# A change to a kernel

A Trainium2 kernel in raw Bass. Each change is traced through the code before it is run; then its result is given, and at the end why.

## The inputs

From the reference program:

~~~python
kernel_name = 'mk_xattn_ffn_d2_seqx_r8_e7f5ba'
~~~

The reference program's inputs, by name, type and shape:

~~~text
x: float32 [16, 128, 256]
ctx_2048: float32 [16, 128, 256]
mask_Bx1x2048_fk1: float32 [16, 1, 256]
L0_xattn_ssm_kernel: float32 [16, 256]
L0_xattn_D: float32 [16]
L0_ffn_gate_w: float32 [1024, 256]
L0_ffn_gate_b: float32 [1024]
L0_ffn_val_w: float32 [1024, 256]
L0_ffn_val_b: float32 [1024]
L0_ffn_out_w: float32 [256, 1024]
L0_ffn_out_b: float32 [256]
L1_xattn_Wq: float32 [128, 128]
L1_xattn_bq: float32 [128]
L1_xattn_Wk: float32 [128, 128]
L1_xattn_bk: float32 [128]
L1_xattn_Wv: float32 [128, 128]
L1_xattn_bv: float32 [128]
L1_ffn_Wc: float32 [512, 256]
L1_ffn_temperature: float32 []
L1_ffn_genes: float32 [512, 32]
L1_ffn_Wd: float32 [256, 32]
L1_ffn_Wu: float32 [256, 32]
L1_ffn_norm_w: float32 [256]
L1_ffn_scale: float32 []
~~~

## The kernel

This version passes the check below. Parts that the changes do not touch are left out, as marked.

~~~python
from contextlib import ExitStack
import concourse.bass as bass
from concourse import mybir
F32 = mybir.dt.float32
BF16 = mybir.dt.bfloat16
U32 = mybir.dt.uint32
ALU = mybir.AluOpType
ACT = mybir.ActivationFunctionType
AX = mybir.AxisListType
P = 128
MAGIC = 12582912.0
LN_EPS = 1e-5
# ... lines 13 to 26 left out
def build(nc, a, out):
    B, C, L = a["x"].shape
    H, HD = a["ssm"].shape[0], C // a["ssm"].shape[0]
    HID = a["gate_w"].shape[0]
    G, GD = a["genes"].shape
    KL, KH, KG = L // P, HID // P, G // P
# ... lines 33 to 43 left out
    assert C == P and L == 2 * P and HD == 8 and K_ALL <= HALF and KG * GD == P
# ... lines 45 to 50 left out
    with ExitStack() as ctx:
# ... lines 52 to 55 left out
        pairs = [ctx.enter_context(nc.psum_tensor(f"pair{i}", [P, 1024], F32)) for i in range(2)]
        banks = [pair[:, 512 * i:512 * (i + 1)] for pair in pairs for i in range(2)]
        banks += [ctx.enter_context(nc.psum_tensor(f"bank{i}", [P, 512], F32)) for i in range(4, 8)]
        ident = sb("ident", [P, P])
        ident16 = sb("ident16", [P, P], BF16)
        half_neg = sb("half_neg", [P, 16])
        wgvT = sb("wgvT", [P, KL, 2 * HID], BF16)
        woT = sb("woT", [P, KH, L], BF16)
        wqkvT = sb("wqkvT", [P, 3, P])
        wcT = sb("wcT", [P, KL, G])
        wduT = sb("wduT", [P, 2 * L])
        genes = sb("genes", [P, KG, GD])
# ... lines 68 to 72 left out
        ones16 = sb("ones16", [P, P], BF16)
# ... lines 74 to 84 left out
        wdu_raw = sb("wdu_raw", [P, 2, 2, KG, GD])
# ... lines 86 to 127 left out
        def ring(n, tile, shape, dt=F32):
            return [inside(tile, shape, dt) for _ in range(n)]
# ... lines 130 to 138 left out
        den32 = [sb(f"den32_{k}", [P, 32]) for k in range(2)]
        x1 = ring(2, "ctx_all", [P, L])
        x1b = ring(2, "ctx_all", [P, L])
        xq = ring(2, "ctx_all", [P, L])
        xqT = inside("ctx_all", [P, KL, P], BF16)
        s6T = inside("ctx_all", [P, P], BF16)
        xn2 = inside("ctx_all", [P, L])
        hqT = inside("ctx_all", [P, KH, P], BF16)
        x2 = inside("ctx_all", [P, 6, L])
        selectors = inside("ctx_all", [P, 2, 4 * HD])
        tanh_g = inside("w_raw", [P, 512])
        val = ring(2, "w_raw", [P, 512])
        hid = inside("w_raw", [P, HID])
        QS = ring(3, "w_raw", [P, GRP, L], BF16)
        ctx_b += ring(NC - 2, "w_raw", [P, L])
        qk = inside("w_int0", [P, 2, L])
        qk_rest = inside("w_int0", [P, 2, L])
        qk_parts = [inside(f"w_int{k + 1}", [P, 3, 2, L], BF16) for k in range(2)]
        neg_max = inside("w_int1", [P, KL, H])
        nm_rest = inside("w_int1", [P, KL, H])
        nm_parts = inside("w_int1", [P, KL, 2, 3, GRP], BF16)
        nm_rows = inside("w_int2", [P, L], BF16)[0:6 * GRP, :]
        exprT = inside("w_int2", [P, P])
        probs = ring(4, "cT", [P, 2, L * KL])
        o_quad = [inside("qT", [P, 4, L]), kv_pair[:].rearrange("p k r j i -> p (k r j i)").rearrange("p (q l) -> p q l", l=L)]
        o_nat = ring(2, "qT", [P, L])
        o_den = ring(2, "qT", [P, L])
        x3 = ring(3, "qT", [P, L])
        xr = ring(3, "qT", [P, L])
        xrT = inside("qT", [P, KL, P])
        down = inside("qT", [P, L])
        logits = ring(2, "toep", [P, G])
        left = inside("toep", [P, G])
        e_all = inside("toep", [P, G])
        e_left = inside("toep", [P, G])
        w_top = inside("toep", [P, G])
        wT = inside("toep", [P, KG, P])
        dx = inside("toep", [P, L])
        dxu = inside("toep", [P, L])
        res = [sb(f"res{k}", [P, L]) for k in range(2)]
        best = sb("best", [P, TOPK])
        best_e = sb("best_e", [P, TOPK])
        made = {}
        def s(name):
            if name not in made:
                made[name] = ctx.enter_context(nc.semaphore(name))
            return made[name]
        (MEAN1, VAR1, RSTD1, NM1, MEAN2, VAR2, RSTD2, NM2, MEAN3, VAR3, RSTD3, NM3, QX, SX, SG, KAPPA, QH, RH, SH, SO,
         NB, WS, RS, R0) = range(24)
        def col(b, n, m=1):
            return st[:, b % 2, n:n + m]
        bank16 = [b[:].bitcast(BF16) for b in banks]
        M, SC, O, X5, X6, X7 = pairs[0], pairs[1], banks[4], banks[5], banks[6], banks[7]
        tops = [slice(HALF * j, HALF * j + K_MAX) for j in range(2)]
        stacks = [slice(HALF * j, HALF * j + K_ALL) for j in range(2)]
        turn5, turn6, turn7, turn_o = {}, {}, {}, {}
        LAST = B - 1
# ... lines 196 to 201 stand in the diff
        @block.tensor
        def _(pe):
            pe.wait_ge(s("ident_ready"), 1)
            pe.sem_inc(s("ident_ready"), -1)
            def sequence(n):
                kind, at = SEQUENCES[n]
                if kind == "x":
                    pe.wait_ge(s("xn_ready"), at + 1)
                    batches = [x_all[:, 2 * at + b, :] for b in range(2)]
                else:
                    pe.wait_ge(s("mirrored"), at + 1)
                    batches = [res[b][:] for b in range(2)]
                if n >= 2:
                    pe.wait_ge(s(f"seq_T{n % 2}_taken"), n // 2)
                for b in range(2):
                    for sh in range(KL):
                        to = (KL * b + sh) * P
                        mm = pe.transpose(banks[6 + n % 2][:, to:to + P], batches[b][:, sh * P:(sh + 1) * P], ident[:])
                mm.then_inc(s(f"seq_T{n % 2}_ready"), 1)
            def convolve(u):
                q, h = u // H, u % H
                pe.wait_ge(s("kv_ready"), u + 1)
                if u >= 2:
                    pe.wait_ge(s("conv_free"), u - 1)
                rhs = kv[u % 2].rearrange("p (s b) j i -> p s (b j i)", b=QB)
                bank, n = banks[2 + u % 2], QB * HD * HD
                for lh in range(KL):
                    for sh in range(lh + 1):
                        mm = pe.matmul(bank[:, lh * n:(lh + 1) * n], toep[:, h, (lh - sh) * P:(lh - sh + 1) * P],
                                       rhs[:, sh, :], start=(sh == 0), stop=(sh == lh))
                mm.then_inc(s("conv_ready"), 1)
            def later_convolve(m, j):
                u = H + PER * m + j
                if m >= 0 and u < UNITS:
                    convolve(u)
            def weights_T(n):
                pe.wait_ge(s("w_int_ready"), n + 1)
                for half in range(2):
                    if n:
                        pe.wait_ge(s("w_T_taken"), 2 * n + half - 1)
                    for m in range(8):
                        if n < 2:
                            at = (4 * half + m % 4) * L + (m // 4) * P
                        else:
                            at = (m % 2) * HID + (4 * half + m // 2) * P
                        mm = pe.transpose(bank16[half][:, m * P:(m + 1) * P], w_int[n][:, at:at + P], ident16[:])
                    mm.then_inc(s("w_T_ready"), 1)
            def in_weights(m, n):
                if m == 0:
                    weights_T(n)
            def out_weights(m):
                if m == 0:
                    weights_T(2)
            def projection_weights(m):
                if m != 0:
                    return
                pe.wait_ge(s("small_ready"), 1)
                pe.wait_ge(s("w_T_taken"), 6)
                for n in range(3):
                    pe.transpose(banks[0][:, n * P:(n + 1) * P], small_raw[:, n, :], ident[:])
                pe.wait_ge(s("mask_rows_in"), 16)
                for k in range(KL):
                    pe.transpose(banks[0][:, 3 * P + k * B:3 * P + (k + 1) * B], mask_rows[:, k * P:(k + 1) * P], ident[0:B, 0:B])
                for n in range(2):
                    for k in range(2):
                        mm = pe.transpose(banks[1][:, (2 * n + k) * P:(2 * n + k + 1) * P],
                                          wdu_raw[:, n, k].rearrange("p r g -> p (r g)"), ident[:])
                mm.then_inc(s("w_T_ready"), 1)
            def choice_weights(m):
                if m != 0:
                    return
                pe.wait_ge(s("w_T_taken"), 7)
                for dk in range(KL):
                    for k in range(KG):
                        mm = pe.transpose(banks[dk][:, k * P:(k + 1) * P], wc_raw[:, k, dk * P:(dk + 1) * P], ident[:])
                mm.then_inc(s("w_T_ready"), 1)
            for n in range(4):
                sequence(n)
            for u in range(H):
                if u in TOEP_AT:
                    pe.wait_ge(s(f"toep{TOEP_AT.index(u)}_in"), 16)
                convolve(u)
                if u == GAMMA_AT:
                    pe.wait_ge(s("ones_ready"), 1)
                    pe.wait_ge(s("abs_sum_ready"), 1)
                    pe.matmul(X5[:, 0:3], ones[:], abs_sum[:], start=True, stop=True).then_inc(s("gamma_sum_ready"), 1)
                if 2 <= u < 2 + len(SEQUENCES) - 4:
                    sequence(u + 2)
            def take5(*user):
                if turn5:
                    pe.wait_ge(s("x5_free"), len(turn5))
# ... lines 293 to 298 stand in the diff
                else:
                    pe.wait_ge(s("seq_T0_taken"), B // 2)
                turn6[user] = len(turn6) + 1
            def take7(*user):
                if turn7:
                    pe.wait_ge(s("x7_free"), len(turn7))
                else:
                    pe.wait_ge(s("seq_T1_taken"), B // 2)
                turn7[user] = len(turn7) + 1
            def take_o(*user):
                if turn_o:
                    pe.wait_ge(s("o_free"), len(turn_o))
                turn_o[user] = len(turn_o) + 1
            def transpose_y(b):
                if not live(b):
                    return
                pe.wait_ge(s("terms_summed"), H * (b // QB + 1))
                take7("y", b)
                for sh in range(KL):
                    mm = pe.transpose(X7[:, sh * P:(sh + 1) * P], yT[:, b // QB, sh, b % QB, :], ident[:])
                mm.then_inc(s("y_T_ready"), 1)
            def transpose_xq(b):
                if not live(b):
                    return
                pe.wait_ge(s("xq_ready"), b + 1)
                pe.wait_ge(s("s6_ready"), b + 1)
                take5("xq", b)
                for n in range(KL):
                    pe.transpose(X5[:, n * P:(n + 1) * P], xq[b % 2][:, n * P:(n + 1) * P], ident[:])
                pe.transpose(bank16[5][:, 2 * L:2 * L + P], s6[b % 2][:], ident16[:]).then_inc(s("xqT_filled"), 1)
            def ffn_in(bank, at):
                for k in range(KL):
                    pe.matmul(bank[:], xqT[:, k, :], wgvT[:, k, at:at + 512], start=(k == 0), stop=False)
                return pe.matmul(bank[:], s6T, b6[:, at:at + 512], start=False, stop=True)
            def gate(b, half):
                if not live(b):
                    return
                if b == 0 and half == 0:
                    pe.wait_ge(s("b6_loaded"), 16 * (2 * NT + 3))
                    pe.wait_ge(s("w_T_taken"), 4)
                take5("gate", b, half)
                ffn_in(X5, 512 * half).then_inc(s("gate_ready"), 1)
            def value(b, half):
                if not live(b):
                    return
                take6("value", b, half)
                ffn_in(X6, HID + 512 * half).then_inc(s("value_ready"), 1)
            def transpose_hidden(b):
                if not live(b):
                    return
                take5("hid", b)
                take6("hid", b)
                for half, bank in enumerate((X5, X6)):
                    pe.wait_ge(s("hq_ready"), 2 * b + half + 1)
                    for m in range(4):
                        n = 4 * half + m
                        mm = pe.transpose(bank[:, m * P:(m + 1) * P], hid[:, n * P:(n + 1) * P], ident[:])
                    mm.then_inc(s("hidT_filled"), 1)
            def ffn_product(b):
# ... lines 358 to 361 left out
                take5("ffn", b)
                for k in range(KH):
                    if k == KH // 2:
                        pe.wait_ge(s("x6_free"), turn6["hid", b])
                    mm = pe.matmul(X5[:, 0:L], hqT[:, k, :], woT[:, k, :], start=(k == 0), stop=(k == KH - 1))
# ... lines 367 to 377 left out
            def project_v(b):
# ... lines 379 to 384 left out
                take7("v", b)
                pe.matmul(X7[:, 0:KL * C], ones16[:], bv3[:].unsqueeze(1).broadcast_to([P, KL, C]), start=True, stop=False)
                for sh in range(KL):
                    cols = slice(sh * P, (sh + 1) * P)
                    mm = pe.matmul(X7[:, cols], ctx_b[b % NC][:, cols], wqkvT[:, 2, :], start=False, stop=(sh == KL - 1))
                mm.then_inc(s("v_bank_ready"), 1)
            def maxima(b, g):
                if not live(b):
                    return
                if b == 0 and g == 0:
                    pe.wait_ge(s("w_T_taken"), 8)
                if g == 0:
                    pe.wait_ge(s(f"qs{b % 3}_loaded"), 16 * 8 * (b // 3 + 1))
                if b or g:
                    pe.wait_ge(s("max_free"), GRP * b + g)
                for th in range(KL):
                    for j in range(2):
                        rows, at = tops[j], 2 * L * j + th * L
                        mm = pe.matmul(M[:, at:at + L], QS[b % 3][rows, g, th * P:(th + 1) * P], KS[b % 3][rows, g, :],
                                       start=True, stop=True)
                mm.then_inc(s("max_ready"), 1)
            def scores(b, g):
                if not live(b):
                    return
                if b == 0 and g == 0:
                    pe.wait_ge(s("conv_free"), UNITS)
                if g == 0:
                    pe.wait_ge(s(f"max_rows{b % 2}_loaded"), 32 * (b // 2 + 1))
                if b == LAST:
                    pe.wait_ge(s("max_free"), GRP * B)
                if b or g:
                    pe.wait_ge(s("scores_free"), GRP * b + (max(g - 1, 0) if b == LAST else g))
                for sh in range(KL):
                    for j in range(2):
                        rows, at = stacks[j], 2 * L * j + sh * L
                        mm = pe.matmul(score_bank(b, g)[:, at:at + L], KS[b % 3][rows, g, sh * P:(sh + 1) * P], QS[b % 3][rows, g, :],
                                       start=True, stop=True)
                mm.then_inc(s("scores_ready"), 1)
            def values(b, q):
                if not live(b):
                    return
                if q == 0:
                    pe.wait_ge(s("x7_free"), turn7["v", b])
                pe.wait_ge(s("scores_free"), GRP * b + 2 * q + 2)
                take_o("values", b, q)
                for sh in range(KL):
                    for jj in range(4):
                        mm = pe.matmul(O[32 * jj:32 * jj + 32, 0:L], v_aug[b % 2][:, sh, 4 * q + jj, :],
                                       probs[(2 * q + jj // 2) % 4][:, jj % 2, sh * L:(sh + 1) * L], start=(sh == 0), stop=(sh == 1))
                mm.then_inc(s("o_ready"), 1)
            def gather_attention(b, q):
                if b != LAST:
                    return
                if q == 0:
                    take6("attention", b)
                    pe.wait_ge(s("selectors_ready"), 2)
                pe.wait_ge(s("o_free"), turn_o["values", b, q])
                to = slice(32 * q, 32 * q + 32)
                pe.matmul(X6[to, L:2 * L], selectors[:, 1], o_quad[b % 2][:, q, :],
                          start=True, stop=True)
                pe.matmul(X6[to, 0:L], selectors[:, 0], o_quad[b % 2][:, q, :], start=True, stop=True
                          ).then_inc(s("attention_gathered"), 1)
# ... lines 447 to 456 stand in the diff
                pe.wait_ge(s("nm_parts_ready"), b + 1)
                take_o("maxima", b)
                for th in range(KL):
                    at = th * P
                    mm = pe.transpose(bank16[4][0:6 * GRP, at:at + P],
                                      nm_parts[:, th].rearrange("p j n g -> p (j n g)"), ident16[:])
                mm.then_inc(s("nm_T_ready"), 1)
            def transpose_xr(b):
# ... lines 465 to 503 stand in the diff
            for m in range(18):
                maxima(m - 7, 0)
                transpose_maxima(m - 8)
                gate(m - 2, 0)
                logits_product(m - 10)
                maxima(m - 7, 1)
                value(m - 2, 0)
                later_convolve(m - 2, 0)
                transpose_y(m)
                later_convolve(m - 2, 1)
                in_weights(m, 0)
                in_weights(m, 1)
                gate(m - 2, 1)
                scores(m - 8, 0)
                later_convolve(m - 2, 2)
                out_weights(m - 1)
                value(m - 2, 1)
                maxima(m - 7, 2)
                transpose_weights(m - 11)
                scores(m - 8, 1)
                later_convolve(m - 2, 3)
                project_qk(m - 5)
                projection_weights(m - 1)
                maxima(m - 7, 3)
                scores(m - 8, 2)
                transpose_xq(m - 1)
                later_convolve(m - 2, 4)
                values(m - 8, 0)
                scores(m - 8, 3)
                maxima(m - 7, 4)
                expressed(m - 11)
                scores(m - 8, 4)
                values(m - 8, 1)
                later_convolve(m - 2, 5)
                maxima(m - 7, 5)
                scores(m - 8, 5)
                down_up(m - 11)
                ffn_product(m - 3)
                scores(m - 8, 6)
                maxima(m - 7, 6)
                choice_weights(m - 2)
                later_convolve(m - 2, 6)
                values(m - 8, 2)
                scores(m - 8, 7)
                maxima(m - 7, 7)
                later_convolve(m - 2, 7)
                transpose_hidden(m - 2)
                transpose_xr(m - 9)
                values(m - 8, 3)
                project_v(m - 6)
            for m in range(18, B + 11):
                gate(m - 2, 0)
                maxima(m - 7, 0)
                transpose_maxima(m - 8)
                logits_product(m - 10)
                maxima(m - 7, 1)
# ... lines 560 to 574 left out
                expressed(m - 11)
# ... lines 576 to 580 left out
                down_up(m - 11)
# ... lines 582 to 597 left out
        def _(sp):
# ... lines 599 to 646 left out
            sp.dma_start(genes[:], a["genes"].rearrange("(k p) c -> p k c", p=P)).then_inc(s("genes_in"), 16)
# ... lines 648 to 677 left out
            def load_x(b):
                if not live(b):
                    return
                if b >= 2:
                    sp.wait_ge(s("x7_free"), turn7["y", b - 2])
# ... lines 683 to 739 left out
            def write_attention(b):
                if not live(b) or b == LAST:
# ... lines 742 to 749 left out
            def load_attention(b):
                if not live(b) or b == LAST:
# ... lines 752 to 761 left out
            def write_inverses(b):
                if not live(b) or b == LAST:
# ... lines 764 to 767 left out
            def spread_inverses(b):
                if not live(b) or b == LAST:
# ... lines 770 to 806 left out
        def _(pool):
            pool.memset(ident[:], 0.0)
# ... lines 809 to 812 left out
            for m in (ident, ident16):
# ... lines 814 to 838 left out
            def clear_operands():
# ... lines 840 to 843 left out
                pool.memset(ones16[:], 1.0)
# ... lines 845 to 930 left out
            def add_output_bias(b):
                if not live(b):
                    return
                pool.wait_ge(s("x7_free"), turn7["y", b])
                if b >= 2:
                    pool.wait_ge(s("x5_free"), turn5["ffn", b - 2])
# ... lines 937 to 961 left out
            def gate_times_value(b, half):
# ... lines 963 to 965 left out
                pool.wait_ge(s("x5_free"), turn5["gate", b, half])
# ... lines 967 to 998 left out
            def make_selectors(b):
                if b != LAST:
                    return
                by_head = ident[:].rearrange("p (j e) -> p j e", e=32)
# ... lines 1003 to 1005 left out
            def add_attention(b):
                if not live(b) or b == LAST:
# ... lines 1008 to 1013 left out
            def normalise_x3(b):
# ... lines 1015 to 1017 left out
                normalise(b, x3[b % 3], xr[b % 3], MEAN3, RSTD3, 1.0 + RMS_EPS, RMS_EPS * LN_EPS, 3, "xr_ready")
            def chosen_weights(b):
                if not live(b) or b == LAST:
# ... lines 1021 to 1024 left out
                pool.tensor_tensor(w_top, e_all, e_left, ALU.subtract).then_inc(s("w_ready"), 1)
            def down_times_xr(b):
                if not live(b) or b == LAST:
                    return
                pool.wait_ge(s("down_ready"), b + 1)
                if b >= 1:
                    pool.wait_ge(s("x7_free"), turn7["down_up", b - 1])
                pool.tensor_tensor(dx, down, xr[b % 3], ALU.mult).then_inc(s("dx_ready"), 1)
            def final_sum(b):
                if not live(b) or b == LAST:
                    return
                pool.wait_ge(s("x7_free"), turn7["down_up", b])
# ... lines 1037 to 1081 left out
        def _(act):
            def copy_query(n):
                i = SEQUENCES.index(("x", n))
                act.wait_ge(s(f"seq_T{i % 2}_ready"), i // 2 + 1)
                act.activation(qT[:, n // 2, :, 2 * n % QB:2 * n % QB + 2, :].rearrange("p s b c -> p b s c"),
                               banks[6 + i % 2][:].rearrange("p (b s c) -> p b s c", b=2, c=C), ACT.Copy
# ... lines 1088 to 1091 left out
            def mirror_context(n):
# ... lines 1093 to 1096 left out
                for b in range(2):
                    mm = act.activation(res[b][:].rearrange("p (k l) -> p k l", l=P),
                                        ctx_all[:, 2 * n + b, :].rearrange("p (k l) -> p k l", l=P)[:, :, ::-1], ACT.Copy)
# ... lines 1100 to 1123 left out
            def round_weights(n):
                act.activation(w_raw[:, n, :], w_raw[:, n, :], ACT.Copy, scale=inv_gammas[:, n:n + 1], bias=MAGIC)
# ... lines 1126 to 1128 left out
            def copy_weights(n):
                for half in range(2):
                    act.wait_ge(s("w_T_ready"), 2 * n + half + 1)
                    src = bank16[half][:, :].rearrange("p (k c) -> p k c", c=P)
                    if n < 2:
                        for dk in range(KL):
                            dst = wgvT[:, dk, HID * n + 512 * half:HID * n + 512 * (half + 1)]
                            mm = act.activation(dst.rearrange("p (k c) -> p k c", c=P), src[:, 4 * dk:4 * dk + 4, :], ACT.Copy)
                    else:
                        dst = woT[:, 4 * half:4 * half + 4, :].rearrange("p k (o c) -> p (k o) c", c=P)
                        mm = act.activation(dst, src, ACT.Copy)
# ... lines 1140 to 1143 left out
            def copy_projection_weights(m):
# ... lines 1145 to 1147 left out
                act.activation(wqkvT[:, 0, :], banks[0][:, 0:P], ACT.Copy, scale=QK_SCALE)
                act.activation(wqkvT[:, 1:3, :].rearrange("p n c -> p (n c)"), banks[0][:, P:3 * P], ACT.Copy)
                act.activation(mask_cols[:].rearrange("p k b -> p (k b)"), banks[0][:, 3 * P:3 * P + KL * B], ACT.Copy)
                act.wait_ge(s("clear_act"), 1)
                act.activation(wduT[:], banks[1][:], ACT.Copy).then_inc(s("w_T_taken"), 1)
            def copy_choice_weights(m):
# ... lines 1154 to 1156 left out
                for dk in range(KL):
                    mm = act.activation(wcT[:, dk, :], banks[dk][:], ACT.Copy, scale=norm_cols[:, dk:dk + 1])
# ... lines 1159 to 1174 left out
            def copy_xqT(b):
# ... lines 1176 to 1178 left out
                act.activation(xqT.rearrange("p k t -> p (k t)"), X5[:, 0:L], ACT.Copy, bias=-MAGIC)
                act.activation(s6T, bank16[5][:, 2 * L:2 * L + P], ACT.Copy).then_inc(s("x5_free"), 1)
            def tanh_gate(b, half):
                if not live(b):
                    return
                act.wait_ge(s("gate_ready"), 2 * b + half + 1)
                act.activation(tanh_g, X5[:], ACT.Tanh, scale=col(b, SG)).then_inc(s("tanh_ready"), 1)
            def copy_value(b, half):
                if not live(b):
                    return
                act.wait_ge(s("value_ready"), 2 * b + half + 1)
                if b >= 1:
                    act.wait_ge(s("hid_ready"), 2 * b + half - 1)
                act.activation(val[half], X6[:], ACT.Copy).then_inc(s("x6_free"), 1)
            def quantise_hidden(b):
                if not live(b):
                    return
                act.wait_ge(s("sh_ready"), b + 1)
                for half in range(2):
                    cols = slice(512 * half, 512 * (half + 1))
                    act.activation(hid[:, cols], hid[:, cols], ACT.Copy, scale=col(b, SH), bias=MAGIC
                                   ).then_inc(s("hq_ready"), 1)
            def copy_hidden_T(b, half):
                if not live(b):
                    return
                bank, free = ((X5, "x5_free"), (X6, "x6_free"))[half]
                act.wait_ge(s("hidT_filled"), 2 * b + half + 1)
                act.activation(hqT[:, 4 * half:4 * half + 4, :].rearrange("p k t -> p (k t)"), bank[:], ACT.Copy,
                               bias=-MAGIC).then_inc(s(free), 1)
            def value_operand(b):
                if not live(b):
                    return
                act.wait_ge(s("v_bank_ready"), b + 1)
                if b >= 2:
                    act.wait_ge(s("o_ready"), 4 * (b - 1))
                for k in range(KL):
                    mm = act.activation(v_aug[b % 2][:, k, :, 0:HD], X7[:, k * C:(k + 1) * C].rearrange("p (h d) -> p h d", d=HD),
                                        ACT.Copy, scale=mask_cols[:, k, b:b + 1])
                mm.then_inc(s("x7_free"), 1)
            def copy_max_rows(b):
                if not live(b):
                    return
                act.wait_ge(s("nm_T_ready"), b + 1)
                if b >= 1:
                    act.wait_ge(s(f"max_rows{(b - 1) % 2}_loaded"), 32 * ((b - 1) // 2 + 1))
                act.activation(nm_rows, bank16[4][0:6 * GRP, 0:L], ACT.Copy).then_inc(s("o_free"), 1)
            def exps(b, g):
                if not live(b):
                    return
                done = 4 * b + g // 2 - 1
                act.wait_ge(s("scores_ready"), GRP * b + g + 1)
                if g % 2 == 0 and done >= 1:
                    act.wait_ge(s("o_ready"), done)
                act.activation(probs[g % 4].rearrange("p j l -> p (j l)"), score_bank(b, g)[:], ACT.Exp).then_inc(s("scores_free"), 1)
            def collect(b, q):
                if not live(b):
                    return
                act.wait_ge(s("o_ready"), 4 * b + q + 1)
                if q == 0 and b >= 2:
                    act.wait_ge(s(f"o{b % 2}_written"), 64 * (b // 2))
                act.activation(o_quad[b % 2][:, q, :], O[:, 0:L], ACT.Copy).then_inc(s("o_free"), 1)
            def copy_xrT(b):
# ... lines 1241 to 1254 stand in the diff
                act.wait_ge(s("nb_ready"), b + 1)
                if b >= 1:
                    act.wait_ge(s("w_ready"), b)
                act.activation(e_all, logits[b % 2], ACT.Exp, bias=col(b, NB), scale=temp_scale[:, 0:1])
            def exp_left(b):
                if not live(b):
                    return
                if b == LAST:
                    act.wait_ge(s("best_found"), 4 * (b + 1))
                else:
                    act.wait_ge(s("best_struck"), 4 * (b + 1))
                    act.activation(e_left, left, ACT.Exp, bias=col(b, NB), scale=temp_scale[:, 0:1])
                act.activation(best_e[:], best[:], ACT.Exp, bias=col(b, NB), scale=temp_scale[:, 0:1],
                               accum_out=col(b, WS)).then_inc(s("exs_ready"), 1)
            def copy_wT(b):
# ... lines 1270 to 1281 stand in the diff
                act.wait_ge(s("down_up_filled"), b + 1)
                act.wait_ge(s("rs_ready"), b + 1)
                if b >= 1:
                    act.wait_ge(s("dx_ready"), b)
                act.activation(down, X7[:, 0:L], ACT.Tanh, scale=col(b, RS)).then_inc(s("down_ready"), 1)
            for m in range(18):
                copy_xqT(m - 3)
                exps(m - 10, 3)
                collect(m - 10, 0)
                copy_projection_weights(m - 4)
                exps(m - 10, 4)
                copy_exprT(m - 13)
                collect(m - 10, 1)
                exps(m - 10, 5)
                quantise_hidden(m - 4)
                tanh_down(m - 13)
                exps(m - 10, 6)
                collect(m - 10, 2)
                exps(m - 10, 7)
                exp_logits(m - 12)
                copy_xrT(m - 11)
                copy_hidden_T(m - 4, 0)
                collect(m - 10, 3)
                copy_hidden_T(m - 4, 1)
                value_operand(m - 8)
                copy_max_rows(m - 9)
                tanh_gate(m - 3, 0)
                exp_left(m - 12)
                copy_logits(m - 11)
                copy_value(m - 3, 0)
                tanh_gate(m - 3, 1)
                exps(m - 9, 0)
                copy_value(m - 3, 1)
                copy_out_weights(m)
                exps(m - 9, 1)
                copy_wT(m - 12)
                copy_choice_weights(m - 4)
                exps(m - 9, 2)
            for m in range(18, B + 13):
                exps(m - 10, 3)
                collect(m - 10, 0)
                exps(m - 10, 4)
                copy_exprT(m - 13)
                collect(m - 10, 1)
                copy_xqT(m - 3)
                exps(m - 10, 5)
                tanh_down(m - 13)
                exps(m - 10, 6)
                quantise_hidden(m - 4)
                exps(m - 10, 7)
                collect(m - 10, 2)
                exp_logits(m - 12)
                copy_xrT(m - 11)
                collect(m - 10, 3)
                copy_hidden_T(m - 4, 0)
                copy_hidden_T(m - 4, 1)
                value_operand(m - 8)
# ... lines 1339 to 1350 left out
        def _(dve):
# ... lines 1352 to 1405 left out
            for u in range(H):
# ... lines 1407 to 1412 left out
                if u == GAMMA_AT:
                    dve.wait_ge(s("gamma_sum_ready"), 1)
                    dve.tensor_scalar(gammas[:], X5[:, 0:3], 1.0 / (HID * L), 1e-5, ALU.mult, ALU.max)
# ... lines 1416 to 1437 left out
            def first_sum(b):
# ... lines 1439 to 1445 left out
                dve.tensor_tensor(x1[b % 2], X7[:, 0:L], x_b[b % 2][:], ALU.add).then_inc(s("x7_free"), 1)
            def gather_x1(b):
                if not live(b):
                    return
                dve.wait_ge(s("x7_free"), turn7["y", b])
# ... lines 1451 to 1474 left out
            def open_gate(b, half):
# ... lines 1476 to 1480 left out
                dve.scalar_tensor_tensor(hid[:, 512 * half:512 * (half + 1)], tanh_g, 1.0, X5[:], ALU.add, ALU.mult
                                         ).then_inc(s("x5_free"), 1)
# ... lines 1483 to 1505 left out
            def second_sum(b):
# ... lines 1507 to 1513 left out
                dve.scalar_tensor_tensor(x2[:, b % 6, :], X5[:, 0:L], col(b, SO), x1b[b % 2], ALU.mult, ALU.add
                                         ).then_inc(s("x5_free"), 1)
            def gather_x2(b):
                if not live(b):
                    return
                dve.wait_ge(s("x5_free"), turn5["ffn", b])
# ... lines 1520 to 1538 left out
                    return
                if g == 0 and b >= 1:
                    dve.wait_ge(s("nm_parts_ready"), b)
                dve.wait_ge(s("max_ready"), GRP * b + g + 1)
                dve.tensor_reduce(neg_max[:, :, 2 * g:2 * g + 2].rearrange("p t j -> p j t"),
                                  M[:].rearrange("p (j t s) -> p j t s", t=KL, s=L), AX.X, ALU.max, negate=True
                                  ).then_inc(s("max_free"), 1)
            def inverse_denominators(b):
                if not live(b) or b == LAST:
                    return
                k = b % 2
                dve.wait_ge(s(f"den{k}_loaded"), 16 * (b // 2 + 1))
                dve.reciprocal(den32[k][:], den32[k][:]).then_inc(s("den_inverted"), 1)
            def mask_denominators(b):
                if not live(b) or b == LAST:
                    return
                k = b % 2
                if b == 0:
                    dve.wait_ge(s("mask32_in"), 16 * H)
                dve.wait_ge(s("den_inverted"), b + 1)
                dve.tensor_tensor(den32[k][:], den32[k][:], mask32_all[:, b, :], ALU.mult).then_inc(s("den_ready"), 1)
            def attention_masked(b):
                if b != LAST:
                    return
                k = b % 2
                dve.wait_ge(s("attention_gathered"), 4)
                dve.wait_ge(s("x3_ready"), b - 1)
                dve.tensor_tensor(o_nat[k], X6[:, 0:L], mask_b[b % NC][:], ALU.mult).then_inc(s("attention_scaled"), 1)
            def attention_inverses(b):
                if b != LAST:
                    return
                dve.wait_ge(s("attention_gathered"), 4)
                dve.wait_ge(s("x3_ready"), b - 1)
                dve.reciprocal(o_den[b % 2], X6[:, L:2 * L]).then_inc(s("attention_scaled"), 1)
            def attention_scaled(b):
                if b != LAST:
                    return
                k = b % 2
                dve.wait_ge(s("attention_scaled"), B - 1 + 2)
                dve.tensor_tensor(o_nat[k], o_nat[k], o_den[k], ALU.mult).then_inc(s("attention_scaled"), 1)
            def attention_added(b):
                if b != LAST:
                    return
                dve.wait_ge(s("attention_scaled"), B - 1 + 3)
                dve.wait_ge(s("res_ready"), b - 2)
                dve.tensor_tensor(x3[b % 3], x2[:, b % 6, :], o_nat[b % 2], ALU.add).then_inc(s("x3_ready"), 1)
            def gather_x3(b):
                if not live(b):
                    return
                dve.wait_ge(s("x3_ready"), b + 1)
                gather(b, 2, x3[b % 3], "var3_ready")
            def moments_x3(b):
                if not live(b):
                    return
                if b >= 2:
                    dve.wait_ge(s("xr_ready"), b - 1)
                moments_of(b, 2, MEAN3, "var3_ready")
# ... lines 1596 to 1602 stand in the diff
            def top_bias(b):
                if not live(b):
                    return
                dve.wait_ge(s("best_found"), 4 * b + 1)
                dve.tensor_scalar(col(b, NB), best[:, 0:1], temp_scale[:, 0:1], -1.0, ALU.mult, ALU.mult).then_inc(
                    s("nb_ready"), 1)
            def top_strike(b, r):
                if not live(b):
                    return
                dve.wait_ge(s("best_found"), 4 * b + r + 1)
                dve.match_replace(left, best[:, 8 * r:8 * r + 8], logits[b % 2] if r == 0 else left, GONE
                                  ).then_inc(s("best_struck"), 1)
            def top_next(b, r):
                if not live(b):
                    return
                dve.wait_ge(s("best_struck"), 4 * b + r)
                dve.max(best[:, 8 * r:8 * r + 8], left).then_inc(s("best_found"), 1)
            def inverse_weight_sum(b):
                if not live(b):
                    return
                dve.wait_ge(s("exs_ready"), b + 1)
                dve.reciprocal(col(b, RS), col(b, WS)).then_inc(s("rs_ready"), 1)
            def choose_last(b):
                if b != LAST:
                    return
                dve.wait_ge(s("exs_ready"), b + 1)
                dve.wait_ge(s("best_struck"), 4 * (b + 1))
                dve.wait_ge(s("wT_filled"), b)
                dve.scalar_tensor_tensor(w_top, left, GONE, e_all, ALU.is_le, ALU.mult).then_inc(s("w_ready"), 1)
            def up_times_xr(b):
                if b != LAST:
                    return
                dve.wait_ge(s("rs_ready"), b + 1)
                dve.wait_ge(s("down_up_filled"), b + 2)
                dve.wait_ge(s("res_ready"), b)
                dve.scalar_tensor_tensor(dxu, X5[:, 0:L], col(b, RS), xr[b % 3], ALU.mult, ALU.mult).then_inc(
                    s("x5_free"), 1)
            def times_down(b):
                if b != LAST:
                    return
                dve.wait_ge(s("down_ready"), b + 1)
                dve.wait_ge(s("x5_free"), turn5["up", b])
                dve.tensor_tensor(dxu, dxu, down, ALU.mult).then_inc(s("dx_ready"), 1)
            def last_sum(b):
                if b != LAST:
                    return
                dve.wait_ge(s("dx_ready"), b + 1)
                dve.wait_ge(s(f"res{b % 2}_out"), 16 * (b // 2))
                dve.tensor_tensor(res[b % 2][:], dxu, x3[b % 3], ALU.add).then_inc(s("res_ready"), 1)
            def down_times_up(b):
                if not live(b) or b == LAST:
                    return
                dve.wait_ge(s("dx_ready"), b + 1)
                if b >= 1:
                    dve.wait_ge(s("res_ready"), b)
                dve.scalar_tensor_tensor(dxu, X7[:, L:2 * L], col(b, RS), dx, ALU.mult, ALU.mult).then_inc(
                    s("x7_free"), 1)
# ... lines 1660 to 1763 left out
_IN = dict(x="x", ctx_2048="ctx", mask_Bx1x2048_fk1="mask", L0_xattn_ssm_kernel="ssm", L0_xattn_D="d",
# ... lines 1765 to 1767 left out
           L1_ffn_genes="genes", L1_ffn_Wd="wd", L1_ffn_Wu="wu", L1_ffn_norm_w="norm_w", L1_ffn_scale="scale")
# ... lines 1769 to 1787 left out
~~~

## The check

Each version is built for the chip and then run in the instruction-level simulator with its race detector on. The run must end, and the outputs must be finite and agree with the reference within bounds. A version can fail by a data race, a semaphore race, a deadlock, NaN or inf, wrong values, a read of memory that it has not written, or a refusal by the build. The simulator fills memory that was never written with NaN and refuses most reads of bytes that still belong to an earlier tile. The race detector takes semaphore waits and drains, with what follows from them, as order. Queue order serves between TensorE's matmuls and transposes, except in the row-tile case below; on another engine it does not order a compute instruction's write after an earlier compute instruction's read, whatever the distance. It also counts as data races, when nothing orders them, two engines on one PSUM bank and 32-partition quadrant, reads included; two matmuls from different row tiles of one tiling mode into one bank and quadrant; and two Pool instructions in which different Q7 cores both read or both write the same 16 partitions, the cores being counted from each operand's start partition. A wait on an engine's compute instruction covers its earlier compute instructions. Most reads of SBUF or PSUM bytes last written under another tensor's name are refused, padding included.

## Change 1, to the kernel above

~~~diff
--- before.py
+++ after.py
@@ -196,6 +196,10 @@
         sc_banks = (SC, M)
         def live(b):
             return 0 <= b < B
+        def end_bank(b):
+            return X5 if b == LAST else X7
+        def end_free(b):
+            return "x5_free" if b == LAST else "x7_free"
         def score_bank(b, g):
             return sc_banks[g % 2] if b == LAST else SC
         block = ctx.enter_context(nc.Block())
@@ -293,6 +297,11 @@
                 else:
                     pe.wait_ge(s("gammas_ready"), 1)
                 turn5[user] = len(turn5) + 1
+            def take_end(user, b):
+                if b == LAST:
+                    take5(user, b)
+                else:
+                    take7(user, b)
             def take6(*user):
                 if turn6:
                     pe.wait_ge(s("x6_free"), len(turn6))
@@ -447,10 +456,8 @@
             def keep_busy(b, k):
                 if b != LAST:
                     return
-                if k == 0:
-                    pe.wait_ge(s("x5_free"), turn5["ffn", b])
-                for _ in range((22, 34)[k]):
-                    pe.matmul(X5[:], ones16[:], wgvT[:, 0, 0:512], start=True, stop=True)
+                for _ in range((20, 22)[k]):
+                    pe.matmul(O[:], ones16[:], wgvT[:, 0, 0:512], start=True, stop=True)
             def transpose_maxima(b):
                 if not live(b):
                     return
@@ -465,39 +472,41 @@
                 if not live(b):
                     return
                 pe.wait_ge(s("xr_ready"), b + 1)
-                take7("xr", b)
+                take_end("xr", b)
                 for n in range(KL):
-                    mm = pe.transpose(X7[:, n * P:(n + 1) * P], xr[b % 3][:, n * P:(n + 1) * P], ident[:])
+                    mm = pe.transpose(end_bank(b)[:, n * P:(n + 1) * P], xr[b % 3][:, n * P:(n + 1) * P], ident[:])
                 mm.then_inc(s("xrT_filled"), 1)
             def logits_product(b):
                 if not live(b):
                     return
-                take7("logits", b)
+                take_end("logits", b)
                 for k in range(KL):
-                    mm = pe.matmul(X7[:], xrT[:, k, :], wcT[:, k, :], start=(k == 0), stop=(k == KL - 1))
+                    mm = pe.matmul(end_bank(b)[:], xrT[:, k, :], wcT[:, k, :], start=(k == 0), stop=(k == KL - 1))
                 mm.then_inc(s("logits_filled"), 1)
             def transpose_weights(b):
                 if not live(b):
                     return
                 pe.wait_ge(s("w_ready"), b + 1)
-                take7("weights", b)
+                take_end("weights", b)
                 for k in range(KG):
-                    mm = pe.transpose(X7[:, k * P:(k + 1) * P], w_top[:, k * P:(k + 1) * P], ident[:])
+                    mm = pe.transpose(end_bank(b)[:, k * P:(k + 1) * P], w_top[:, k * P:(k + 1) * P], ident[:])
                 mm.then_inc(s("wT_filled"), 1)
             def expressed(b):
                 if not live(b):
                     return
-                take7("expressed", b)
+                take_end("expressed", b)
                 for k in range(KG):
-                    mm = pe.matmul(X7[GD * k:GD * (k + 1), 0:P], genes[:, k, :], wT[:, k, :], start=True, stop=True)
+                    mm = pe.matmul(end_bank(b)[GD * k:GD * (k + 1), 0:P], genes[:, k, :], wT[:, k, :], start=True, stop=True)
                 mm.then_inc(s("expr_filled"), 1)
             def down_up(b):
                 if not live(b):
                     return
-                take7("down_up", b)
                 if b != LAST:
+                    take7("down_up", b)
                     pe.matmul(X7[:], exprT, wduT[:], start=True, stop=True).then_inc(s("down_up_filled"), 1)
                     return
+                take7("down", b)
+                pe.wait_ge(s("x5_free"), turn5["expressed", b])
                 pe.matmul(X7[:, 0:L], exprT, wduT[:, 0:L], start=True, stop=True).then_inc(s("down_up_filled"), 1)
                 take5("up", b)
                 pe.matmul(X5[:, 0:L], exprT, wduT[:, L:2 * L], start=True, stop=True).then_inc(s("down_up_filled"), 1)
@@ -1241,14 +1250,16 @@
                 if not live(b):
                     return
                 act.wait_ge(s("xrT_filled"), b + 1)
-                act.activation(xrT.rearrange("p k t -> p (k t)"), X7[:, 0:L], ACT.Copy).then_inc(s("x7_free"), 1)
+                if b == LAST:
+                    act.wait_ge(s("logits_filled"), b)
+                act.activation(xrT.rearrange("p k t -> p (k t)"), end_bank(b)[:, 0:L], ACT.Copy).then_inc(s(end_free(b)), 1)
             def copy_logits(b):
                 if not live(b):
                     return
                 act.wait_ge(s("logits_filled"), b + 1)
                 if b >= 2:
                     act.wait_ge(s("best_struck"), 4 * (b - 2) + 1)
-                act.activation(logits[b % 2], X7[:], ACT.Copy).then_inc(s("x7_free"), 1)
+                act.activation(logits[b % 2], end_bank(b)[:], ACT.Copy).then_inc(s(end_free(b)), 1)
             def exp_logits(b):
                 if not live(b):
                     return
@@ -1270,12 +1281,16 @@
                 if not live(b):
                     return
                 act.wait_ge(s("wT_filled"), b + 1)
-                act.activation(wT.rearrange("p k t -> p (k t)"), X7[:], ACT.Copy).then_inc(s("x7_free"), 1)
+                if b == LAST:
+                    act.wait_ge(s("expr_filled"), b)
+                act.activation(wT.rearrange("p k t -> p (k t)"), end_bank(b)[:], ACT.Copy).then_inc(s(end_free(b)), 1)
             def copy_exprT(b):
                 if not live(b):
                     return
                 act.wait_ge(s("expr_filled"), b + 1)
-                act.activation(exprT, X7[:, 0:P], ACT.Copy).then_inc(s("x7_free"), 1)
+                if b == LAST:
+                    act.wait_ge(s("down_up_filled"), b)
+                act.activation(exprT, end_bank(b)[:, 0:P], ACT.Copy).then_inc(s(end_free(b)), 1)
             def tanh_down(b):
                 if not live(b):
                     return
@@ -1596,7 +1611,7 @@
             def top_first(b):
                 if not live(b):
                     return
-                dve.wait_ge(s("x7_free"), turn7["logits", b])
+                dve.wait_ge(s(end_free(b)), (turn5 if b == LAST else turn7)["logits", b])
                 if b >= 1:
                     dve.wait_ge(s("exs_ready"), b)
                 dve.max(best[:, 0:8], logits[b % 2]).then_inc(s("best_found"), 1)
~~~

### Trace

1. Hunks in order.
 - `end_bank`/`end_free` choose X5/`x5_free` for LAST and X7/`x7_free` otherwise.
 - `take_end` chooses `take5` or `take7`.
 - `keep_busy` loses its `x5_free` wait, writes O (bank 4) and has counts 20 and 22.
 - `transpose_xr`, `logits_product`, `transpose_weights` and `expressed` write `end_bank(b)`.
 - `down_up` for LAST takes X7 as `("down", b)` and waits for `turn5["expressed", b]`.
 - `copy_xrT`, `copy_wT` and `copy_exprT` read `end_bank`, and for LAST gain waits on `logits_filled`, `expr_filled` and `down_up_filled`. `copy_logits` changes bank and semaphore only.
 - `top_first` waits on the matching semaphore and turn.

2. Names and keys. X5 and X7 are bound before `end_bank` is defined. `take5(user, b)` stores the tuple key `(user, b)`, so `turn5["logits", b]` and `turn5["expressed", b]` exist. The tensor block is written before the vector block, so `top_first` finds its key. `("down_up", LAST)` is no longer in `turn7`. Its printed users are `down_times_xr` (reads b-1, returns at LAST) and `final_sum` (returns at LAST). Both look up at most LAST-1, which is still recorded. Uses in left-out lines cannot be seen.

3. Does the X5 count balance for LAST? Let N be `turn5["ffn", LAST]`. `second_sum(LAST)` raises `x5_free` to N. By m = LAST+9 the calls of `gate`, `transpose_xq` and `transpose_hidden` have returned as not live. The sequence is then:
 - xr waits N, `copy_xrT` gives N+1.
 - logits waits N+1, `copy_logits` gives N+2.
 - weights waits N+2, `copy_wT` gives N+3.
 - expressed waits N+3, `copy_exprT` gives N+4.
 - up waits N+4, `up_times_xr` gives N+5.

 `times_down` waits for `turn5["up", b]` = N+5. Each increment follows a PE instruction that waited for the previous one, so ACT and DVE never increment concurrently and each threshold has a single increment that meets it.

4. Does the X7 count balance? LAST removes four takes and four increments. The final take is "down", after `down_up(LAST-1)`. That turn is released by `down_times_up(LAST-1)` with `.then_inc(s("x7_free"), 1)`. It follows `dx_ready`, hence `tanh_down(LAST-1)`, the other reader of that bank. The PE write for "down" is therefore ordered after both reads. A first-batch turn or a middle one, b = 5 say, is untouched, since both helpers select X7.

5. Is xrT overwritten under a running product? `copy_xrT(LAST)` writes the single `xrT` that `logits_product(LAST-1)` reads. X7 ordered this before. `act.wait_ge(s("logits_filled"), b)` with b = LAST needs batches 0 to LAST-1, exactly LAST increments. The write after the earlier `copy_xrT` is ordered by the same wait, because that product waited for it.

6. The same for wT and exprT. `expressed(LAST-1)` reads wT, and `expr_filled >= LAST` covers it. `down_up(LAST-1)` reads exprT; each batch before LAST increments `down_up_filled` once, so `>= LAST` means that product is done. Readers of the new data: `expressed(LAST)` takes X5 at N+3, after `copy_wT`. The X7 "down" product no longer shares a bank with `copy_exprT`, and the explicit wait on `turn5["expressed", b]` restores the order.

7. What else did the X7 chain order implicitly? One candidate is RS: `inverse_weight_sum(LAST)` writes `col(b, RS)`, the slot that `down_times_up(LAST-2)` read on the same DVE, and queue order does not serve there. Formerly logits(LAST) waited for that X7 release; now it does not. A remaining path: before `exp_left(LAST)` on ACT, `tanh_down(LAST-1)` is issued (m-13 against m-12). It waits for `down_up_filled >= LAST`, and `down_up(LAST-1)` took X7 after `down_times_up(LAST-2)` released it. `exs_ready(LAST)` comes after, so the slot is ordered. The tail of that ACT loop, with its `exp_left`, is left out, but an `exp_left` near the end matches the first loop.

8. Logits slot: `copy_logits(LAST)` overwrites `logits[b % 2]`, read by ACT in `exp_logits(LAST-2)`. `transpose_weights(LAST-2)`, at m = LAST+9, waits for `w_ready`, which rests on `exs_ready` from an ACT instruction after that read. `logits_product(LAST)` is issued one trip later, so `logits_filled` carries the order. DVE readers are covered by `best_struck >= 4(b-2)+1`. `e_all` keeps its `w_ready >= b`, and `w_top` keeps `wT_filled >= b`.

9. Is `down`, or the WS slot, exposed? `tanh_down(LAST)` keeps `dx_ready >= b`. For WS, `tanh_down(LAST-2)` waited for `rs_ready`, so ACT passed the reciprocal of that slot long before writing it again. `dxu` keeps `res_ready >= b` in `up_times_xr`.

10. Is O free when `keep_busy` writes it with no wait of its own? Readers of bank 4 are `copy_max_rows` and `collect`. `transpose_maxima(LAST)` takes O before `values(LAST, 0)`, and the four values turns each wait for the previous release. After `values(LAST, 3)` the only reader is `collect(LAST, 3)`. `gather_attention(LAST, 3)` makes PE wait `o_free >= turn_o["values", b, 3]`, so any `keep_busy` issued after it is ordered. No taker of O follows for LAST. The call sites are in the left-out part of the second PE loop; a call before that gather would collide with `collect`. Filler for the wait before xr and the wait before weights sits naturally after the gather, but this is unproved here.

11. Legality of the filler: `ones16[:]` [128,128] against 512 bf16 columns fills one fp32 bank, which the Trainium skill's PSUM page allows as one matmul's limit. Nothing reads O afterwards, so overwriting it is harmless. K is 128, so no row tiles arise; `expressed` writes 32-partition column strips of X5 with K of 128.

12. Does X5 collide with another engine? Before xr(LAST) the last reader is `second_sum(LAST)`, covered by N. The removed `keep_busy` writes were the only other late X5 traffic, and they were on PE. The removed wait protected only X5.

13. Can the added waits deadlock? `logits_product(LAST-1)` is early in trip LAST+9 and does not depend on `copy_xrT(LAST)`. `expressed(LAST-1)` and `down_up(LAST-1)` are in trip LAST+10, before weights(LAST) in LAST+11. `down_up(LAST-1)` needs `copy_exprT(LAST-1)`, one ACT trip ahead of `copy_exprT(LAST)`. The waits point backwards in every queue, so no cycle appears.

14. Weighing: no printed line leaves an unordered access. The riskiest new access is the unguarded filler into O, closed by the `o_free` wait in `gather_attention` provided the hidden calls follow it. Next is exprT into the X7 product, closed by `turn5["expressed", b]`. A pass is the forecast, with a PSUM race at O as the alternative.

Verdict before the run: it passes the check (chance of passing: 86 in 100).

### Result

The version passed the check.

## Why change 1 passed

A near version failed with a data race:

~~~text
RaceCondition: Single-core race (core 0)
WRITE(w_int2) without proper synchronization with prior op READ(w_int2) which is PE instruction #2756, but this WRITE is only synchronized with PE instructions through #2755.
Prior Instruction I-3898 :  PE Matmult wait:S[x7_free]>=107 out=[dt.float32@bank7_set:[[512, 128], [1, 256]]] in=[dt.float32@wduT_set:[[512, 128], [1, 256]], dt.float32@w_int2_set+896:[[1024, 128], [1, 128]]] start_tensor_calc=True stop_tensor_calc=True tile_size=(128, 128) tile_position=(0, 0)  update:S[down_up_filled]++1
[cut]
~~~

From that version to this one:

~~~diff
--- before.py
+++ after.py
@@ -507,4 +507,5 @@
                     return
                 take7("down", b)
+                pe.wait_ge(s("x5_free"), turn5["expressed", b])
                 pe.matmul(X7[:, 0:L], exprT, wduT[:, 0:L], start=True, stop=True).then_inc(s("down_up_filled"), 1)
                 take5("up", b)
~~~

The riskiest spot is `exprT` for the last batch. `copy_exprT` fills it on ACT from X5, and the "down" product reads it while writing X7. In the passing kernel before the change, `expressed` and `down_up` both used X7, so `take7("down_up", b)` waited for the copy's `x7_free` increment. Now the last copy raises `x5_free`, and `take7("down", b)` says nothing about it.

`pe.wait_ge(s("x5_free"), turn5["expressed", b])`, the only line that separates the two versions, supplies the missing order: that turn is met by `copy_exprT`'s own increment.

The near version's message fits. I-3898 writes 256 columns of `bank7_set`, reads `wduT_set` and `w_int2_set`, waits only for `x7_free` >= 107 and raises `down_up_filled`. That is the last batch's "down" matmul. The unordered write to `w_int2` is likely `copy_exprT(LAST)`; its instruction is cut from the message. That write is synchronised only through PE #2755, likely the last `expressed` matmul behind `expr_filled`, while the reader is #2756.

The deciding rule is the check's: queue order serves between TensorE's matmuls and transposes, the row-tile case apart, and does not order PE against ACT, which here needs a wait. The architecture page of the Trainium skill likewise says engines synchronise only through semaphores. The chip was not run.

The trace in hindsight. The forecast was right. Step 6 decided it: it named the lost X7 link between `copy_exprT` and the "down" product and the wait that restores it, which the near version's race confirms.

Step 12 is false in "the only other late X5 traffic": the last batch's "up" product, behind `take5("up", b)`, also writes X5 late, and `up_times_xr` reads it. Step 3 had counted both.

Steps 7, 8, 10 and 13 rest partly on left-out lines of the second PE and ACT loops. The pass settles for the simulator the open doubt of step 10 about bank O, and step 2's doubt about unseen users of the old `turn7` key; it does not show those lines.

To carry over. When part of a chain moves to another PSUM bank, list the SBUF buffers, such as `exprT`, whose order hung on the old bank's free semaphore, and check that a wait or drain, or what follows from one, still orders each.
